# Job-completion signalling on the scalar and vector engines in a hand-synchronised gated cross-attention and mixture-of-experts kernel

A Trainium2 kernel in raw Bass, reviewed for correctness before it was run.

## The reference

~~~python
import numpy as np
import jax
import jax.numpy as jnp
def _softmax(x, axis=-1):
    return jax.nn.softmax(x, axis=axis)
def _gelu(x):
    return jax.nn.gelu(x, approximate=True)
def _silu(x):
    return jax.nn.silu(x)
def _sigmoid(x):
    return jax.nn.sigmoid(x)
def _layernorm(x, axis=-1, eps=1e-05):
    m = jnp.mean(x, axis=axis, keepdims=True)
    v = jnp.var(x, axis=axis, keepdims=True)
    return (x - m) / jnp.sqrt(v + eps)
def _scatter_add(tgt, idx, src, axis=0):
    return tgt.at[idx].add(src)
def _segment_sum(src, seg, n):
    return jax.ops.segment_sum(src, seg, n)
kernel_name = 'mk_flamingo_gated_d1_seqx_r8_fd175f'
def setup_inputs(seed: int=0):
    np.random.seed(seed)
    _w = jnp.asarray
    def _rec_inputs():
        import jax
        import jax.numpy as jnp
        _rk = jax.random.key(seed)
        x = 7.22e-05 + 1 * jax.random.normal(jax.random.fold_in(_rk, 1), (8, 128, 256), jnp.float32)
        _lenS = 128 - jax.random.randint(jax.random.fold_in(_rk, 7), (8,), 0, max(1, 128 // 4) + 1, jnp.int32)
        _lenS2 = 128 - jax.random.randint(jax.random.fold_in(_rk, 8), (8,), 0, max(1, 128 // 4) + 1, jnp.int32)
        _ctx_2048P = jax.random.normal(jax.random.fold_in(_rk, 11), (8, 16, 256), jnp.float32)
        _ctx_2048c = jax.random.dirichlet(jax.random.fold_in(_rk, 511), 0.3 * jnp.ones((16,), jnp.float32), (8, 128))
        _ctx_2048t = jnp.einsum('bsk,bkd->bsd', _ctx_2048c, _ctx_2048P)
        _ctx_2048t = _ctx_2048t * jax.lax.rsqrt(jnp.mean(jnp.square(_ctx_2048t)) + 1e-12) * 0.953939
        ctx_2048 = 4.13588e-05 + 0.999923 * (_ctx_2048t + 0.3 * jax.random.normal(jax.random.fold_in(_rk, 611), (8, 128, 256), jnp.float32))
        _validS = jnp.arange(128)[None, :] < _lenS[:, None]
        _validS2 = jnp.arange(128)[None, :] < _lenS2[:, None]
        _causal = jnp.tril(jnp.ones((128, 128), dtype=bool))
        mask_SxS2_bc0 = jnp.logical_not(jnp.broadcast_to(_validS2[0:1, :], (128, 128)))
        mask_BxS2_bk0 = jnp.logical_not(jnp.broadcast_to(_validS2[:, :], (8, 128)))
        _g = jax.random.normal(jax.random.fold_in(_rk, 9001), (2, 1), jnp.float32)
        _g = jnp.sign(_g) * jnp.maximum(jnp.abs(_g), 1.0) + (_g == 0) * 1.0
        g_xattn = _g[0]
        g_ffn = _g[1]
        return (x, ctx_2048, mask_SxS2_bc0, mask_BxS2_bk0, g_xattn, g_ffn)
    x, ctx_2048, mask_SxS2_bc0, mask_BxS2_bk0, g_xattn, g_ffn = _rec_inputs()
    def _L0_xattn_setup():
        import jax, jax.numpy as jnp
        import numpy as np
        B, LQ, LKV = (4, 128, 128)
        HID, H, G = (256, 32, 8)
        HD = HID // H
        HPG = H // G
        key = jax.random.key(seed)
        ks = jax.random.split(key, 10)
        s = 0.02
        inp = {'X': jax.random.normal(ks[0], (B, LQ, HID), jnp.float32), 'encoder_output': jax.random.normal(ks[1], (B, LKV, HID), jnp.float32), 'causal_mask': jnp.triu(jnp.ones((LQ, LKV), bool), 1), 'padding_mask': jnp.zeros((B, LKV), bool).at[B // 2:, LKV - LKV // 4:].set(True), 'Wq': jax.random.normal(ks[2], (HID, HID), jnp.float32) * s, 'bq': jnp.zeros((HID,), jnp.float32), 'Wk': jax.random.normal(ks[3], (G * HD, HID), jnp.float32) * s, 'bk': jnp.zeros((G * HD,), jnp.float32), 'Wv': jax.random.normal(ks[4], (G * HD, HID), jnp.float32) * s, 'bv': jnp.zeros((G * HD,), jnp.float32), 'Wo': jax.random.normal(ks[5], (HID, HID), jnp.float32) * s, 'bo': jnp.zeros((HID,), jnp.float32)}
        return inp
    _L0_xattn_all = _L0_xattn_setup()
    _L0_xattn_in = {k: v for k, v in _L0_xattn_all.items() if k in ('Wq', 'bq', 'Wk', 'bk', 'Wv', 'bv', 'Wo', 'bo')}
    del _L0_xattn_all
    def _L0_ffn_setup():
        import jax, jax.numpy as jnp
        import numpy as np
        B, T, D, F, E, K = (2, 128, 256, 96, 16, 2)
        key = jax.random.key(seed)
        k0, k1, k2, k3, k4 = jax.random.split(key, 5)
        scale = 0.02
        return {'x': jax.random.normal(k0, (B, T, D), dtype=jnp.float32), 'router_w': jax.random.normal(k1, (D, E), dtype=jnp.float32) * scale, 'gate_w': jax.random.normal(k2, (E, D, F), dtype=jnp.float32) * scale, 'up_w': jax.random.normal(k3, (E, D, F), dtype=jnp.float32) * scale, 'down_w': jax.random.normal(k4, (E, F, D), dtype=jnp.float32) * scale}
    _L0_ffn_all = _L0_ffn_setup()
    _L0_ffn_in = {k: v for k, v in _L0_ffn_all.items() if k in ('router_w', 'gate_w', 'up_w', 'down_w')}
    del _L0_ffn_all
    return {'x': x, 'ctx_2048': ctx_2048, 'mask_SxS2_bc0': mask_SxS2_bc0, 'mask_BxS2_bk0': mask_BxS2_bk0, 'g_xattn': g_xattn, 'g_ffn': g_ffn, 'L0_xattn_Wq': _L0_xattn_in['Wq'], 'L0_xattn_bq': _L0_xattn_in['bq'], 'L0_xattn_Wk': _L0_xattn_in['Wk'], 'L0_xattn_bk': _L0_xattn_in['bk'], 'L0_xattn_Wv': _L0_xattn_in['Wv'], 'L0_xattn_bv': _L0_xattn_in['bv'], 'L0_xattn_Wo': _L0_xattn_in['Wo'], 'L0_xattn_bo': _L0_xattn_in['bo'], 'L0_ffn_router_w': _L0_ffn_in['router_w'], 'L0_ffn_gate_w': _L0_ffn_in['gate_w'], 'L0_ffn_up_w': _L0_ffn_in['up_w'], 'L0_ffn_down_w': _L0_ffn_in['down_w']}
def reference(x, ctx_2048, mask_SxS2_bc0, mask_BxS2_bk0, g_xattn, g_ffn, L0_xattn_Wq, L0_xattn_bq, L0_xattn_Wk, L0_xattn_bk, L0_xattn_Wv, L0_xattn_bv, L0_xattn_Wo, L0_xattn_bo, L0_ffn_router_w, L0_ffn_gate_w, L0_ffn_up_w, L0_ffn_down_w):
    import jax
    import jax.numpy as jnp
    def _L0_xattn_ref(X, encoder_output, causal_mask, padding_mask, Wq, bq, Wk, bk, Wv, bv, Wo, bo):
        import jax, jax.numpy as jnp
        import numpy as np
        B, LQ, LKV = (4, 128, 128)
        HID, H, G = (256, 32, 8)
        HD = HID // H
        HPG = H // G
        b = X.shape[0]
        q = X @ Wq.T + bq
        k = encoder_output @ Wk.T + bk
        v = encoder_output @ Wv.T + bv
        q = q.reshape(b, LQ, G, HPG, HD).transpose(0, 2, 3, 1, 4)
        k = k.reshape(b, LKV, G, HD).transpose(0, 2, 1, 3)
        v = v.reshape(b, LKV, G, HD).transpose(0, 2, 1, 3)
        scores = jnp.einsum('bgrqd,bgkd->bgrqk', q, k) / jnp.sqrt(jnp.float32(HD))
        scores = jnp.where(causal_mask[None, None, None, :, :], -jnp.inf, scores)
        scores = jnp.where(padding_mask[:, None, None, None, :], -jnp.inf, scores)
        w = jax.nn.softmax(scores, axis=-1)
        out = jnp.einsum('bgrqk,bgkd->bgrqd', w, v)
        out = out.reshape(b, H, LQ, HD).transpose(0, 2, 1, 3).reshape(b, LQ, HID)
        return out @ Wo.T + bo
    def _L0_ffn_ref(x, router_w, gate_w, up_w, down_w):
        import jax, jax.numpy as jnp
        import numpy as np
        B, T, D, F, E, K = (2, 128, 256, 96, 16, 2)
        scores = jnp.einsum('btd,de->bte', x, router_w).astype(jnp.float32)
        probs = jax.nn.softmax(scores, axis=-1)
        routing_weights, routing_idx = jax.lax.top_k(probs, K)
        routing_weights = routing_weights / jnp.sum(routing_weights, axis=-1, keepdims=True)
        routing_weights = routing_weights.astype(x.dtype)
        one_hot = jax.nn.one_hot(routing_idx, E, dtype=x.dtype)
        combine = jnp.einsum('btk,btke->bte', routing_weights, one_hot)
        g = jnp.einsum('btd,edf->ebtf', x, gate_w)
        u = jnp.einsum('btd,edf->ebtf', x, up_w)
        h = jax.nn.silu(g) * u
        expert_out = jnp.einsum('ebtf,efd->ebtd', h, down_w)
        out = jnp.einsum('ebtd,bte->btd', expert_out, combine)
        return out
    x = x + jnp.tanh(g_xattn[0]) * _L0_xattn_ref(_layernorm(x, axis=-1), ctx_2048, mask_SxS2_bc0, mask_BxS2_bk0, L0_xattn_Wq, L0_xattn_bq, L0_xattn_Wk, L0_xattn_bk, L0_xattn_Wv, L0_xattn_bv, L0_xattn_Wo, L0_xattn_bo)
    x = x + jnp.tanh(g_ffn[0]) * _L0_ffn_ref(_layernorm(x, axis=-1), L0_ffn_router_w, L0_ffn_gate_w, L0_ffn_up_w, L0_ffn_down_w)
    return x
_drawn_inputs = setup_inputs
def setup_inputs(seed=0):
    import zlib
    import numpy as np
    out = dict(_drawn_inputs(seed))
    spreads = {'L0_xattn_bq': (0.0, 0.8),
     'L0_xattn_bk': (0.0, 0.8),
     'L0_xattn_bv': (0.0, 0.296),
     'L0_xattn_bo': (0.0, 0.1)}
    factors = {'L0_xattn_Wq': 8.0,
     'L0_xattn_Wk': 8.0,
     'L0_ffn_router_w': 8.0,
     'L0_ffn_gate_w': 8.0,
     'L0_ffn_up_w': 8.0,
     'L0_ffn_down_w': 8.0}
    for name, (base, spread) in spreads.items():
        noise = np.random.default_rng([zlib.crc32(name.encode()), seed]).standard_normal(out[name].shape)
        drawn = base * np.exp(spread * noise) if base else spread * noise
        out[name] = jnp.asarray(drawn.astype(out[name].dtype))
    for name, factor in factors.items():
        out[name] = (out[name] * factor).astype(out[name].dtype)
    return out
~~~

## The kernel before

This version failed with a semaphore race:

~~~text
SemaphoreRace: DVE (I-755) increments semaphore 126:job_lo from 9 to 10 and is not ordered after PE (I-1748)'s wait for it >= 8, which can be met by DVE (I-745) (incremented it to 7), DVE (I-748) (incremented it to 8) and also by DVE (I-745) (incremented it to 7) and this update: on hardware the wait may pass after either.
~~~

~~~python
import numpy as np
from contextlib import ExitStack
import concourse.bass as bass
from concourse import mybir
P = 128
NB = 8
L = 128
NT = NB * L
D = 256
DC = D // P
HD = 8
G = 8
R = 4
NQ = 2
TH = NT // NQ
TPH = NB // NQ
E = 16
F = 96
EPS = 1e-5
BIG = float(2 ** 100)
SCALE = 1.0 / float(np.sqrt(np.float32(HD)))
VW = 32
KZ = 3
WR = 3
GU = 2 * DC * F
C_ID, C_GH, C_GL, C_IOTA, C_EPS, C_MH, C_ONE, C_N = 0, 128, 136, 144, 160, 168, 176, 180
F32 = mybir.dt.float32
F32R = mybir.dt.float32r
BF16 = mybir.dt.bfloat16
U8 = mybir.dt.uint8
U32 = mybir.dt.uint32
ALU = mybir.AluOpType
ACT = mybir.ActivationFunctionType
X = mybir.AxisListType.X
def shape_constants():
    c = np.zeros((P, C_N), np.float32)
    p = np.arange(P)[:, None]
    g = np.arange(G)[None, :]
    c[:, C_ID:C_ID + P] = np.eye(P)
    c[:, C_GH:C_GH + G] = (p % 64) // HD == g
    low = (p // HD == g) & (p < 64)
    pick = ((p - 64) % G == g) & (p >= 64) & (p < 64 + 2 * G)
    c[:, C_GL:C_GL + G] = low | pick
    c[:, C_IOTA:C_IOTA + E] = np.arange(E)
    c[:, C_EPS:C_EPS + NB] = EPS
    c[:, C_MH:C_MH + NB] = -0.5
    c[:, C_ONE] = 1.0
    return c
def build(nc, x, ctx_in, m_qk, m_pad, g_x, g_f, Wq, bq, Wk, bk, Wv, bv, Wo, bo, Rw, Gw, Uw, Dw, consts, out):
    es = ExitStack()
    with es:
        def sb(name, shape, dt=F32):
            return es.enter_context(nc.sbuf_tensor(name, shape, dt))
        def sem(name):
            return es.enter_context(nc.semaphore(name))
        cst = sb("cst", [P, C_N])
        ident = cst[:, C_ID:C_ID + P]
        ident_b = sb("ident_b", [P, P], BF16)
        x_sb = sb("x_sb", [P, NB, D])
        xb_sb = sb("xb_sb", [P, NB, D])
        c_sb = sb("c_sb", [P, NB, D])
        xn = sb("xn", [P, NB, D])
        wq_n = sb("wq_n", [P, DC, D])
        wkv_n = sb("wkv_n", [P, D])
        wo_n = sb("wo_n", [P, DC, D])
        wq = [sb(f"wq{i}", [P, DC, R, 2, G, HD], F32R) for i in range(2)]
        wkv = [sb(f"wkv{i}", [P, DC, 192], F32R) for i in range(2)]
        wo = [sb(f"wo{i}", [P, DC, D], F32R) for i in range(2)]
        rw_n = sb("rw_n", [P, DC, E])
        rw = [sb(f"rw{i}", [P, DC, P], F32R) for i in range(2)]
        xT = [sb(f"xT{i}", [P, DC, NT], F32R) for i in range(2)]
        cT = [sb(f"cT{i}", [P, DC, NT], F32R) for i in range(2)]
        brow = sb("brow", [1, 384])
        bperm = sb("bperm", [1, 6 * P])
        bias = sb("bias", [P, 8])
        q1 = sb("q1", [P, R, NT], F32R)
        q2 = sb("q2", [P, R, NT], F32R)
        kh = sb("kh", [P, NT], F32R)
        kl = sb("kl", [P, NT], F32R)
        kzh = sb("kzh", [P, KZ, G, L], F32R)
        kzl = sb("kzl", [P, KZ, G, L], F32R)
        vT = sb("vT", [P, NT])
        vz = sb("vz", [P, NB, G, VW])
        mqk_u = sb("mqk_u", [P, L], U8)
        pad_u = sb("pad_u", [P, NB * L], U8)
        mqk = sb("mqk", [P, L])
        padf = sb("padf", [P, NB * L])
        cmask = sb("cmask", [P, NB, L], BF16)
        bo_b = sb("bo_b", [P, D])
        gate = sb("gate", [P, 2])
        tg = sb("tg", [P, 2])
        stats = sb("stats", [P, NB, 6])
        mv = sb("mv", [P, NB, 2])
        vare = sb("vare", [P, NB])
        rstd = sb("rstd", [P, NB])
        mneg = sb("mneg", [P, R, G])
        mt = sb("mt", [P, R, 80], F32R)
        pT = sb("pT", [P, 2, G // 2, R * L])
        o_sb = sb("o_sb", [P, 2, R * L])
        rden = sb("rden", [P, 2, R, G // 2])
        an = sb("an", [P, G, R, HD])
        aT = [sb(f"aT{i}", [P, DC, L], F32R) for i in range(2)]
        s16 = vT
        sn = sb("sn", [P, NB, E])
        top = sb("top", [P, NB, 8])
        topi = sb("topi", [P, NB, 8], U32)
        topf = sb("topf", [P, NB, 8])
        dif = sb("dif", [P, NB])
        e2 = sb("e2", [P, NB])
        den2 = sb("den2", [P, NB])
        w1 = sb("w1", [P, NB])
        w2 = sb("w2", [P, NB])
        cb1 = sb("cb1", [P, NB, E])
        cb2 = sb("cb2", [P, NB, E])
        comb = sb("comb", [P, NB, E])
        p_flat = pT[:].rearrange("p h j n -> p (h j n)")
        q_flat = q1[:].rearrange("p r n -> p (r n)")
        act_g = p_flat[0:F, 0:2 * TH].rearrange("p (s n) -> p s n", s=2)
        hf_ = p_flat[0:F, 2 * TH:3 * TH]
        hh = q_flat[0:F, 0:2 * TH].rearrange("p (s n) -> p s n", s=2)
        hl = q_flat[0:F, 2 * TH:4 * TH].rearrange("p (s n) -> p s n", s=2)
        zero = sb("zero", [P, 1])
        def gu_view(t):
            return t[:, 0:WR * 2 * DC * F].rearrange("p (s m c f) -> p s m c f", s=WR, m=2, c=DC)
        def d_view(t):
            return t[0:F, WR * 2 * DC * F:WR * (2 * DC * F + D)].rearrange("p (s n) -> p s n", s=WR)
        c_flat = c_sb[:].rearrange("p b d -> p (b d)")
        cT_flat = [t[:].rearrange("p c n -> p (c n)") for t in cT]
        raw_gu, raw_d = gu_view(c_flat), d_view(c_flat)
        w_gu, w_d = [gu_view(t) for t in cT_flat], [d_view(t) for t in cT_flat]
        bank = [es.enter_context(nc.psum_tensor(f"bank{i}", [P, 512], F32)) for i in range(8)]
        d_cst, d_wkv, d_wq, d_wo, d_ctx, d_x, d_b, d_bo, d_mask, d_gate, d_rw = (
            sem(n) for n in ("d_cst", "d_wkv", "d_wq", "d_wo", "d_ctx", "d_x", "d_b", "d_bo", "d_mask", "d_gate", "d_rw"))
        d_raw = [sem(f"d_raw{i}") for i in range(WR)]
        d_out = sem("d_out")
        pool_init = sem("pool_init")
        pool_step = sem("pool_step")
        mask_ok = sem("mask_ok")
        xb_ok = sem("xb_ok")
        kz_ok = sem("kz_ok")
        var_ok = sem("var_ok")
        rstd_ok = sem("rstd_ok")
        xn_ok = sem("xn_ok")
        brow_ok = sem("brow_ok")
        job_done = sem("job_done")
        job_hi = sem("job_hi")
        job_lo = sem("job_lo")
        s_done = sem("s_done")
        max_ok = sem("max_ok")
        m_parts = sem("m_parts")
        e_rows = sem("e_rows")
        st_done = sem("st_done")
        p_done = sem("p_done")
        pv_done = sem("pv_done")
        o_ok = sem("o_ok")
        misc_done = sem("misc_done")
        misc_free = sem("misc_free")
        an_ok = sem("an_ok")
        aT_ok = sem("aT_ok")
        x1_ok = sem("x1_ok")
        vec = sem("vec")
        act = sem("act")
        tg_ok = sem("tg_ok")
        rw_ok = sem("rw_ok")
        dif_ok, e2_ok = sem("dif_ok"), sem("e2_ok")
        w_ok = sem("w_ok")
        g_done = sem("g_done")
        u_done = sem("u_done")
        a_ok = sem("a_ok")
        h_ok = sem("h_ok")
        y_done = sem("y_done")
        y_free = sem("y_free")
        JOBS = ["bias", "wkv", "wq", "wo", "c00", "c01", "c10", "c11", "k0", "v0", "k1", "v1", "vn"]
        for h in range(NQ):
            JOBS += [f"x{h}{c}" for c in range(DC)] + [f"q{h}{r}" for r in range(R)]
        NA = len(JOBS)
        JOBS2 = [f"y{h}{c}" for h in range(NQ) for c in range(DC)] + [f"s{h}" for h in range(NQ)] + ["sn"]
        JOBS += JOBS2
        jn = {n: i for i, n in enumerate(JOBS)}
        def jbank(n):
            return bank[jn[n] % 8]
        def mi(kind, b):
            if kind == "MT":
                return 0 if b == 0 else 5 * (b - 1) + 2
            if b == NB - 1:
                return 5 * b + {"TO0": 1, "TO1": 2, "AT": 3, "WO": 4}[kind]
            return 5 * b + {"TO0": 1, "TO1": 3, "AT": 4, "WO": 5}[kind]
        def mbank(kind, b):
            return bank[6 + mi(kind, b) % 2]
        def toks(t):
            return slice(t * L, (t + 1) * L)
        def half(h):
            return slice(h * TH, (h + 1) * TH)
        block = es.enter_context(nc.Block())
        @block.sync
        def _(sp):
            sp.dma_start(cst[:], consts).then_inc(d_cst, 16)
            sp.dma_start(c_sb[:, 0:TPH, :], ctx_in[0:TPH].rearrange("b p d -> p b d")).then_inc(d_ctx, 16)
            sp.dma_start(wkv_n[0:64, :], Wk).then_inc(d_wkv, 16)
            sp.dma_start(wkv_n[64:128, :], Wv).then_inc(d_wkv, 16)
            sp.dma_start(x_sb[:, 0:TPH, :], x[0:TPH].rearrange("b p d -> p b d")).then_inc(d_x, 16)
            sp.dma_start(wq_n[:], Wq.rearrange("(o p) d -> p o d", p=P)).then_inc(d_wq, 16)
            sp.wait_ge(d_ctx, 16)
            sp.dma_start(c_sb[:, TPH:NB, :], ctx_in[TPH:NB].rearrange("b p d -> p b d")).then_inc(d_ctx, 16)
            sp.wait_ge(d_x, 16)
            sp.dma_start(x_sb[:, TPH:NB, :], x[TPH:NB].rearrange("b p d -> p b d")).then_inc(d_x, 16)
            sp.dma_start(wo_n[:], Wo.rearrange("(o p) d -> p o d", p=P)).then_inc(d_wo, 16)
            sp.dma_start(mqk_u[:], m_qk).then_inc(d_mask, 16)
            sp.dma_start(pad_u[:], m_pad.rearrange("(a b) k -> a (b k)", a=1).to_broadcast([P, NB * L])).then_inc(d_mask, 16)
            sp.dma_start(rw_n[:], Rw.rearrange("(c p) e -> p c e", p=P)).then_inc(d_rw, 16)
            sp.wait_ge(job_done, jn["c11"] + 1)
            for e in range(E):
                if e >= WR:
                    sp.wait_ge(w_ok, e - WR + 1)
                s = e % WR
                sp.dma_start(raw_gu[:, s, 0], Gw[e].rearrange("(c p) f -> p c f", p=P)).then_inc(d_raw[s], 16)
                sp.dma_start(raw_gu[:, s, 1], Uw[e].rearrange("(c p) f -> p c f", p=P)).then_inc(d_raw[s], 16)
                sp.dma_start(raw_d[:, s], Dw[e]).then_inc(d_raw[s], 16)
            for h in range(NQ):
                sp.wait_ge(y_free, (E - 1) * 2 * NQ + 2 * (h + 1))
                sp.dma_start(out[h * TPH:(h + 1) * TPH].rearrange("b p d -> p b d"),
                             x_sb[:, h * TPH:(h + 1) * TPH, :]).then_inc(d_out, 16)
            sp.wait_ge(d_out, 16 * NQ)
        @block.gpsimd
        def _(pool):
            n_own = [0]
            def step(ins):
                n_own[0] += 1
                ins.then_inc(pool_step, 1)
                pool.wait_ge(pool_step, n_own[0])
            pool.memset(zero[:], 0.0)
            pool.memset(bperm[:], 0.0)
            pool.memset(mt[:].bitcast(F32), 0.0)
            pool.memset(kl[:].bitcast(F32), 1.0)
            pool.memset(q2[:].bitcast(F32), 0.0)
            pool.memset(rw[0][:].bitcast(F32), 0.0)
            pool.memset(rw[1][:].bitcast(F32), 0.0)
            pool.memset(vz[:], 0.0).then_inc(pool_init, 1)
            pool.wait_ge(pool_init, 1)
            pool.memset(vz[:, :, :, HD:HD + 1], 1.0).then_inc(pool_init, 1)
            pool.wait_ge(d_cst, 16)
            pool.tensor_copy(ident_b[:], ident).then_inc(pool_init, 1)
            for h in range(NQ):
                t = slice(h * TPH, (h + 1) * TPH)
                pool.wait_ge(var_ok, h + 1)
                step(pool.tensor_tensor(vare[:, t], mv[:, t, 1], cst[:, C_EPS:C_EPS + TPH], ALU.add))
                pool.tensor_tensor(rstd[:, t], vare[:, t], cst[:, C_MH:C_MH + TPH], ALU.pow).then_inc(rstd_ok, 1)
            def separate_keys(b):
                if b >= KZ:
                    pool.wait_ge(st_done, G * (b - KZ + 1))
                s = b % KZ
                for dst, src, col, last in ((kzh, kh, C_GH, False), (kzl, kl, C_GL, True)):
                    ins = pool.tensor_tensor(
                        dst[:, s],
                        src[:, toks(b)].bitcast(F32).unsqueeze(1).to_broadcast([P, G, L]),
                        cst[:, col:col + G].unsqueeze(2).to_broadcast([P, G, L]), ALU.mult)
                    ins.then_inc(kz_ok, 1)
            pool.wait_ge(job_lo, jn["k0"] + 1)
            separate_keys(0)
            pool.wait_ge(vec, 2)
            pool.tensor_tensor(cmask[:], padf[:].rearrange("p (b k) -> p b k", b=NB),
                               mqk[:].unsqueeze(1).to_broadcast([P, NB, L]), ALU.add).then_inc(mask_ok, 1)
            separate_keys(1)
            pool.wait_ge(tg_ok, 1)
            pool.wait_ge(d_bo, 16)
            step(pool.tensor_tensor(bo_b[:], bo_b[:], tg[:, 0:1].to_broadcast([P, D]), ALU.mult))
            pool.wait_ge(d_x, 32)
            pool.tensor_tensor(xb_sb[:], x_sb[:], bo_b[:].unsqueeze(1).to_broadcast([P, NB, D]), ALU.add).then_inc(xb_ok, 1)
            pool.wait_ge(job_lo, jn["k1"] + 1)
            separate_keys(2)
            def split_expert(e):
                s = e % WR
                pool.wait_ge(d_raw[s], 48 * (e // WR + 1))
                if e == 0:
                    pool.wait_ge(job_done, jn["v1"] + 1)
                if e >= WR:
                    pool.wait_ge(y_done, 2 * NQ * (e - WR + 1))
                gu = raw_gu[:, s]
                pool.tensor_tensor(w_gu[0][:, s], gu, zero[:].unsqueeze(2).unsqueeze(3).to_broadcast([P, 2, DC, F]), ALU.add)
                step(pool.tensor_tensor(w_d[0][:, s], raw_d[:, s], zero[0:F].to_broadcast([F, D]), ALU.add))
                pool.tensor_tensor(w_gu[1][:, s], gu, w_gu[0][:, s].bitcast(F32), ALU.subtract)
                pool.tensor_tensor(w_d[1][:, s], raw_d[:, s], w_d[0][:, s].bitcast(F32), ALU.subtract).then_inc(w_ok, 1)
            for b in range(3, NB):
                separate_keys(b)
                if b - 3 < WR:
                    split_expert(b - 3)
            for h in range(NQ):
                t = slice(h * TPH, (h + 1) * TPH)
                pool.wait_ge(var_ok, NQ + h + 1)
                step(pool.tensor_tensor(vare[:, t], mv[:, t, 1], cst[:, C_EPS:C_EPS + TPH], ALU.add))
                pool.tensor_tensor(rstd[:, t], vare[:, t], cst[:, C_MH:C_MH + TPH], ALU.pow).then_inc(rstd_ok, 1)
            for e in range(WR, E):
                split_expert(e)
        @block.scalar
        def _(sc):
            n_own = [0]
            def step(ins):
                n_own[0] += 1
                ins.then_inc(act, 1)
                sc.wait_ge(act, n_own[0])
            sc.dma_start(brow[0:1, 0:256], bq.rearrange("(a n) -> a n", a=1)).then_inc(d_b, 16)
            sc.dma_start(brow[0:1, 256:320], bk.rearrange("(a n) -> a n", a=1)).then_inc(d_b, 16)
            sc.dma_start(brow[0:1, 320:384], bv.rearrange("(a n) -> a n", a=1)).then_inc(d_b, 16)
            sc.dma_start(gate[:, 0:1], g_x.rearrange("(a n) -> a n", a=1).to_broadcast([P, 1])).then_inc(d_gate, 16)
            sc.dma_start(gate[:, 1:2], g_f.rearrange("(a n) -> a n", a=1).to_broadcast([P, 1])).then_inc(d_gate, 16)
            sc.dma_start(bo_b[:], bo.rearrange("(a n) -> a n", a=1).to_broadcast([P, D])).then_inc(d_bo, 16)
            sc.wait_ge(d_gate, 32)
            nc.scalar.activation(tg[:], gate[:], ACT.Tanh).then_inc(tg_ok, 1)
            def job(name):
                sc.wait_ge(job_done, jn[name] + 1)
                ps = jbank(name)
                k = name[0]
                if name == "bias" or name in ("vn", "sn"):
                    return sc.sem_inc(job_hi, 1)
                if name == "wkv":
                    v = ps[:, 0:256].rearrange("p (c n) -> p c n", c=DC)
                    nc.scalar.copy(wkv[0][:, :, 0:64], v[:, :, 0:64])
                    return nc.scalar.copy(wkv[0][:, :, 64:192], v).then_inc(job_hi, 1)
                if name == "wq":
                    for c in range(DC):
                        src = ps[:, c * D:(c + 1) * D].rearrange("p (g r d) -> p r g d", g=G, r=R)
                        for u in range(2):
                            ins = nc.scalar.copy(wq[0][:, c, :, u], src)
                    return ins.then_inc(job_hi, 1)
                if name == "wo":
                    return nc.scalar.copy(wo[0][:], ps[:].rearrange("p (c n) -> p c n", c=DC)).then_inc(job_hi, 1)
                if k in "xcy":
                    h, c = int(name[1]), int(name[2])
                    dst = (cT if k == "c" else xT)[0]
                    return nc.scalar.copy(dst[:, c, half(h)], ps[:]).then_inc(job_hi, 1)
                if k == "k":
                    return nc.scalar.activation(kh[:, half(int(name[1]))], ps[:], ACT.Identity,
                                                bias=bias[:, 4:5]).then_inc(job_hi, 1)
                if k == "v":
                    return nc.scalar.activation(vT[64:128, half(int(name[1]))], ps[64:128, :], ACT.Identity,
                                                bias=bias[64:128, 5:6]).then_inc(job_hi, 1)
                if k == "q":
                    h, r = int(name[1]), int(name[2])
                    nc.scalar.activation(q2[0:64, r, half(h)], ps[0:64, :], ACT.Identity, bias=bias[0:64, r:r + 1])
                    return nc.scalar.activation(q1[:, r, half(h)], ps[:], ACT.Identity,
                                                bias=bias[:, r:r + 1]).then_inc(job_hi, 1)
                if k == "s":
                    return nc.scalar.copy(s16[0:E, half(int(name[1]))], ps[0:E, :]).then_inc(job_hi, 1)
            for name in JOBS[:NA]:
                if name == "k0":
                    sc.wait_ge(job_lo, jn["bias"] + 1)
                job(name)
            def copy_o(b, hf):
                sc.wait_ge(pv_done, 2 * b + hf + 1)
                if b:
                    sc.wait_ge(misc_done, mi(f"TO{hf}", b - 1) + 1)
                nc.scalar.copy(o_sb[:, hf], bank[4 + hf][:]).then_inc(o_ok, 1)
            for b in range(NB):
                for i in range(G):
                    n = G * b + i
                    sc.wait_ge(st_done, n + 1)
                    if b and i % 4 == 0:
                        sc.wait_ge(pv_done, 2 * (b - 1) + i // 4 + 1)
                    nc.scalar.activation(pT[:, i // 4, i % 4, :], bank[2 + n % 2][:], ACT.Exp,
                                         scale=SCALE).then_inc(p_done, 1)
                    if i == 6:
                        copy_o(b, 0)
                copy_o(b, 1)
            for name in JOBS[NA:]:
                job(name)
            sc.wait_ge(dif_ok, 1)
            nc.scalar.activation(e2[:], dif[:], ACT.Exp).then_inc(e2_ok, 1)
            for e in range(E):
                for h in range(NQ):
                    n = NQ * e + h
                    sc.wait_ge(g_done, n + 1)
                    if n >= 2:
                        sc.wait_ge(h_ok, n - 1)
                    nc.scalar.activation(act_g[:, n % 2], bank[n % 2][0:F, :], ACT.Silu).then_inc(a_ok, 1)
        @block.vector
        def _(ve):
            n_own = [0]
            def own(ins):
                n_own[0] += 1
                return ins.then_inc(vec, 1)
            def settle():
                ve.wait_ge(vec, n_own[0])
            def normalise(ln):
                for h in range(NQ):
                    if ln == 0:
                        ve.wait_ge(d_x, 16 * (h + 1))
                    for t in range(h * TPH, (h + 1) * TPH):
                        own(nc.vector.bn_stats(stats[:, t], x_sb[:, t]))
                    settle()
                    for t in range(h * TPH, (h + 1) * TPH):
                        ins = nc.vector.bn_aggr(mv[:, t], stats[:, t])
                    ins.then_inc(var_ok, 1)
                    if h == 0:
                        yield
                for h in range(NQ):
                    ve.wait_ge(rstd_ok, NQ * ln + h + 1)
                    for t in range(h * TPH, (h + 1) * TPH):
                        ins = nc.vector.tensor_scalar(xn[:, t], x_sb[:, t], mv[:, t, 0:1], rstd[:, t:t + 1],
                                                      ALU.subtract, ALU.mult)
                    ins.then_inc(xn_ok, 1)
                yield
            def low(dst, ps, hi, name, bias_col=None):
                if bias_col is None:
                    return nc.vector.tensor_tensor(dst, ps, hi.bitcast(F32), ALU.subtract)
                return nc.vector.scalar_tensor_tensor(dst, ps, bias_col, hi.bitcast(F32), ALU.add, ALU.subtract)
            def job(name):
                ps = jbank(name)
                k = name[0]
                ve.wait_ge(job_hi, jn[name] + 1)
                ve.wait_ge(job_done, jn[name] + 1)
                if name == "bias":
                    ins = nc.vector.tensor_copy(bias[:, 0:6], ps[:, 0:6])
                elif name == "wkv":
                    v = ps[:, 0:256].rearrange("p (c n) -> p c n", c=DC)
                    low(wkv[1][:, :, 0:64], v[:, :, 0:64], wkv[0][:, :, 0:64], name)
                    ins = low(wkv[1][:, :, 64:192], v, wkv[0][:, :, 64:192], name)
                elif name == "wq":
                    for c in range(DC):
                        src = ps[:, c * D:(c + 1) * D].rearrange("p (g r d) -> p r g d", g=G, r=R)
                        for u in range(2):
                            ins = low(wq[1][:, c, :, u], src, wq[0][:, c, :, u], name)
                elif name == "wo":
                    ins = low(wo[1][:], ps[:].rearrange("p (c n) -> p c n", c=DC), wo[0][:], name)
                elif k in "xcy":
                    h, c = int(name[1]), int(name[2])
                    t = cT if k == "c" else xT
                    ins = low(t[1][:, c, half(h)], ps[:], t[0][:, c, half(h)], name)
                elif k == "k":
                    s = half(int(name[1]))
                    if name == "k0":
                        ve.wait_ge(pool_init, 1)
                    ins = low(kl[0:64, s], ps[0:64, :], kh[0:64, s], name, bias[0:64, 4:5])
                elif name == "vn":
                    ve.wait_ge(pool_init, 2)
                    ins = nc.vector.tensor_copy(vz[:, :, :, 0:HD], ps[:].rearrange("p (b g d) -> p b g d", b=NB, g=G))
                elif k == "q":
                    h, r = int(name[1]), int(name[2])
                    ins = low(q1[64:128, r, half(h)], ps[64:128, :], q1[64:128, r, half(h)], name, bias[64:128, r:r + 1])
                elif name == "sn":
                    ins = nc.vector.tensor_copy(sn[:], ps[:, 0:NB * E].rearrange("p (b e) -> p b e", b=NB))
                elif k in "vs":
                    return ve.sem_inc(job_lo, 1)
                return ins.then_inc(job_lo, 1)
            ve.wait_ge(d_b, 48)
            ve.wait_ge(pool_init, 1)
            bp = bperm[0:1, 0:R * P].rearrange("p (r u g d) -> p r u g d", r=R, u=2, g=G)
            for u in range(2):
                nc.vector.tensor_copy(bp[:, :, u], brow[0:1, 0:256].rearrange("p (g r d) -> p r g d", g=G, r=R))
            nc.vector.tensor_copy(bperm[0:1, 512:576], brow[0:1, 256:320])
            nc.vector.tensor_copy(bperm[0:1, 576:640], brow[0:1, 256:320])
            nc.vector.tensor_copy(bperm[0:1, 704:768], brow[0:1, 320:384]).then_inc(brow_ok, 1)
            ve.wait_ge(d_mask, 32)
            own(nc.vector.tensor_scalar(mqk[:], mqk_u[:], -BIG, None, ALU.mult))
            own(nc.vector.tensor_scalar(padf[:], pad_u[:], -BIG, None, ALU.mult))
            ln1 = normalise(0)
            next(ln1)
            ve.wait_ge(d_rw, 16)
            own(nc.vector.tensor_copy(rw[0][:, :, 0:E], rw_n[:]))
            settle()
            own(nc.vector.tensor_tensor(rw[1][:, :, 0:E], rw_n[:], rw[0][:, :, 0:E].bitcast(F32), ALU.subtract))
            for name in JOBS[:jn["c00"]]:
                job(name)
            next(ln1)
            for name in JOBS[jn["c00"]:NA]:
                job(name)
            def row_max(b, i):
                n = G * b + i
                r, hf = i // 2, i % 2
                ve.wait_ge(s_done, n + 1)
                nc.vector.tensor_reduce(mneg[:, r, 4 * hf:4 * hf + 4], bank[n % 2][:].rearrange("p (g k) -> p g k", g=4),
                                        X, ALU.max, negate=True).then_inc(max_ok, 1)
            def max_parts(b):
                ve.wait_ge(max_ok, G * (b + 1))
                if b:
                    ve.wait_ge(misc_done, mi("MT", b - 1) + 1)
                own(nc.vector.tensor_copy(mt[:, :, 64:72], mneg[:]))
                settle()
                nc.vector.tensor_tensor(mt[:, :, 72:80], mneg[:], mt[:, :, 64:72].bitcast(F32), ALU.subtract).then_inc(m_parts, 1)
            def take_max_rows(b):
                ve.wait_ge(misc_done, mi("MT", b) + 1)
                nc.vector.tensor_copy(q2[64:80, :, toks(b)],
                                      mbank("MT", b)[64:80, :].rearrange("p (r q) -> p r q", r=R)).then_inc(misc_free, 1)
            def norm_rows(b, hf):
                n = mi(f"TO{hf}", b)
                ve.wait_ge(misc_done, n + 1)
                v = mbank(f"TO{hf}", b)[:].rearrange("p (r j c) -> p r j c", r=R, c=VW)
                own(nc.vector.reciprocal(rden[:, hf], v[:, :, :, HD]))
                settle()
                if b and hf == 0:
                    ve.wait_ge(misc_done, mi("AT", b - 1) + 1)
                a = an[:, 4 * hf:4 * hf + 4].rearrange("p j r d -> p r j d")
                nc.vector.tensor_tensor(a, v[:, :, :, 0:HD], rden[:, hf].unsqueeze(3).to_broadcast([P, R, 4, HD]),
                                        ALU.mult).then_inc(misc_free, 1)
            def split_aT(b):
                ve.wait_ge(misc_done, mi("AT", b) + 1)
                ps = mbank("AT", b)[:, 0:D].rearrange("p (c q) -> p c q", c=DC)
                if b:
                    ve.wait_ge(misc_done, mi("WO", b - 1) + 1)
                own(nc.vector.tensor_copy(aT[0][:], ps))
                settle()
                nc.vector.tensor_tensor(aT[1][:], ps, aT[0][:].bitcast(F32), ALU.subtract).then_inc(misc_free, 1)
            def residual(b):
                ve.wait_ge(misc_done, mi("WO", b) + 1)
                if b == 0:
                    ve.wait_ge(xb_ok, 1)
                nc.vector.scalar_tensor_tensor(x_sb[:, b], mbank("WO", b)[:, 0:D], tg[:, 0:1], xb_sb[:, b],
                                               ALU.mult, ALU.add).then_inc(misc_free, 1)
            for i in range(G):
                row_max(0, i)
            max_parts(0)
            take_max_rows(0)
            for b in range(NB):
                for i in range(G):
                    if b + 1 < NB:
                        row_max(b + 1, i)
                    if b and i == 0:
                        norm_rows(b - 1, 1)
                    if b and i == 2:
                        split_aT(b - 1)
                    if b and i == 4:
                        residual(b - 1)
                if b + 1 < NB:
                    max_parts(b + 1)
                norm_rows(b, 0)
                if b + 1 < NB:
                    take_max_rows(b + 1)
            norm_rows(NB - 1, 1)
            split_aT(NB - 1)
            residual(NB - 1)
            ve.wait_ge(misc_free, 5 * NB)
            ln2 = normalise(1)
            next(ln2)
            next(ln2)
            for name in JOBS[NA:]:
                job(name)
            ve.wait_ge(job_lo, jn["sn"] + 1)
            for t in range(NB):
                own(nc.vector.max(top[:, t], sn[:, t]))
            settle()
            for t in range(NB):
                own(nc.vector.max_index(topi[:, t], top[:, t], sn[:, t]))
            nc.vector.tensor_tensor(dif[:], top[:, :, 1], top[:, :, 0], ALU.subtract).then_inc(dif_ok, 1)
            settle()
            own(nc.vector.tensor_copy(topf[:, :, 0:2], topi[:, :, 0:2]))
            ve.wait_ge(e2_ok, 1)
            own(nc.vector.tensor_scalar(den2[:], e2[:], 1.0, None, ALU.add))
            settle()
            own(nc.vector.reciprocal(w1[:], den2[:]))
            settle()
            own(nc.vector.tensor_scalar(w1[:], w1[:], tg[:, 1:2], None, ALU.mult))
            settle()
            own(nc.vector.tensor_tensor(w2[:], w1[:], e2[:], ALU.mult))
            settle()
            for t in range(NB):
                iota = cst[:, C_IOTA:C_IOTA + E]
                own(nc.vector.tensor_scalar(cb1[:, t], iota, topf[:, t, 0:1], w1[:, t:t + 1], ALU.is_equal, ALU.mult))
                own(nc.vector.tensor_scalar(cb2[:, t], iota, topf[:, t, 1:2], w2[:, t:t + 1], ALU.is_equal, ALU.mult))
            settle()
            own(nc.vector.tensor_tensor(comb[:], cb1[:], cb2[:], ALU.add))
            settle()
            def hidden(n):
                ve.wait_ge(a_ok, n + 1)
                ve.wait_ge(u_done, n + 1)
                own(nc.vector.tensor_tensor(hf_, act_g[:, n % 2], bank[2 + n % 2][0:F, :], ALU.mult))
                settle()
                if n >= 2:
                    ve.wait_ge(y_done, 2 * (n - 1))
                own(nc.vector.tensor_copy(hh[:, n % 2], hf_))
                settle()
                nc.vector.tensor_tensor(hl[:, n % 2], hf_, hh[:, n % 2].bitcast(F32), ALU.subtract).then_inc(h_ok, 1)
            def add_up(n):
                e, h = n // NQ, n % NQ
                for y in range(2):
                    m = 2 * n + y
                    ve.wait_ge(y_done, m + 1)
                    for u in range(2):
                        t = h * TPH + 2 * y + u
                        ins = nc.vector.scalar_tensor_tensor(x_sb[:, t], bank[4 + m % 4][:, u * D:(u + 1) * D],
                                                             comb[:, t, e:e + 1], x_sb[:, t], ALU.mult, ALU.add)
                    ins.then_inc(y_free, 1)
            for n in range(NQ * E + 1):
                if n < NQ * E:
                    hidden(n)
                if n >= 1:
                    if n >= 1 + NQ:
                        ve.wait_ge(y_free, 2 * (n - NQ))
                    add_up(n - 1)
        @block.tensor
        def _(pe):
            def mm(dst, a, b, start, stop):
                return nc.tensor.matmul(dst, a, b, start=start, stop=stop, skip_group_check=True)
            def three(dst, st, mv_, chunks):
                terms = [(st[0], mv_[0]), (st[0], mv_[1]), (st[1], mv_[0])]
                last = None
                for c in range(chunks):
                    for k, (a, b) in enumerate(terms):
                        last = mm(dst, a(c), b(c), c == 0 and k == 0, c == chunks - 1 and k == 2)
                return last
            def job(name):
                n = jn[name]
                if n >= 8:
                    pe.wait_ge(job_lo, n - 7)
                ps = jbank(name)
                k = name[0]
                if name == "bias":
                    pe.wait_ge(brow_ok, 1)
                    pe.wait_ge(d_cst, 16)
                    for j in range(6):
                        ins = mm(ps[:, j:j + 1], bperm[0:1, j * P:(j + 1) * P], cst[0:1, C_ONE:C_ONE + 1], True, True)
                elif name == "wkv":
                    pe.wait_ge(d_wkv, 32)
                    for c in range(DC):
                        ins = nc.tensor.transpose(ps[:, c * P:(c + 1) * P], wkv_n[:, c * P:(c + 1) * P], ident)
                elif name in ("wq", "wo"):
                    src = wq_n if name == "wq" else wo_n
                    pe.wait_ge(d_wq if name == "wq" else d_wo, 16)
                    for c in range(DC):
                        for o in range(DC):
                            ins = nc.tensor.transpose(ps[:, c * D + o * P:c * D + (o + 1) * P],
                                                      src[:, o, c * P:(c + 1) * P], ident)
                elif k in "xcy":
                    h, c = int(name[1]), int(name[2])
                    if k == "c":
                        pe.wait_ge(d_ctx, 16 * (h + 1))
                    else:
                        pe.wait_ge(xn_ok, (h + 1) + (NQ if k == "y" else 0))
                    src = c_sb if k == "c" else xn
                    for t in range(TPH):
                        ins = nc.tensor.transpose(ps[:, toks(t)], src[:, h * TPH + t, c * P:(c + 1) * P], ident)
                elif name == "vn":
                    pe.wait_ge(job_hi, jn["v1"] + 1)
                    for b in range(NB):
                        ins = nc.tensor.transpose(ps[:, b * 64:(b + 1) * 64], vT[64:128, toks(b)], ident[64:128, 64:128])
                elif k in "kv":
                    h = int(name[1])
                    pe.wait_ge(job_lo, jn[f"c{h}1"] + 1)
                    cols = slice(0, 128) if k == "k" else slice(64, 192)
                    ins = three(ps[:], [lambda c, i=i: wkv[i][:, c, cols] for i in range(2)],
                                [lambda c, i=i: cT[i][:, c, half(h)] for i in range(2)], DC)
                elif k == "q":
                    h, r = int(name[1]), int(name[2])
                    pe.wait_ge(job_lo, jn[f"x{h}1"] + 1)
                    ins = three(ps[:], [lambda c, i=i: wq[i][:, c, r].rearrange("p u g d -> p (u g d)") for i in range(2)],
                                [lambda c, i=i: xT[i][:, c, half(h)] for i in range(2)], DC)
                elif name == "sn":
                    pe.wait_ge(job_hi, jn["s1"] + 1)
                    for t in range(NB):
                        ins = nc.tensor.transpose(ps[:, t * E:(t + 1) * E], s16[0:E, toks(t)], ident[0:E, 0:E])
                elif k == "s":
                    h = int(name[1])
                    pe.wait_ge(job_lo, jn[f"y{h}1"] + 1)
                    ins = three(ps[:], [lambda c, i=i: rw[i][:, c] for i in range(2)],
                                [lambda c, i=i: xT[i][:, c, half(h)] for i in range(2)], DC)
                ins.then_inc(job_done, 1)
            for name in JOBS[:NA]:
                job(name)
            def scores_q(b, i):
                n = G * b + i
                r, hf = i // 2, i % 2
                if n >= 2:
                    pe.wait_ge(max_ok, n - 1)
                if i == 0:
                    pe.wait_ge(kz_ok, 2 * (b + 1))
                s, g4, ps = b % KZ, slice(4 * hf, 4 * hf + 4), bank[n % 2]
                mm(ps[:], q1[:, r, toks(b)], kzh[:, s, g4].rearrange("p g k -> p (g k)"), True, False)
                mm(ps[:], q2[:, r, toks(b)], kzl[:, s, g4].rearrange("p g k -> p (g k)"), False, False)
                mm(ps[:], ident_b[:], cmask[:, b].unsqueeze(1).to_broadcast([P, 4, L]), False, True).then_inc(s_done, 1)
            def scores_k(b, g):
                n = G * b + g
                if n >= 2:
                    pe.wait_ge(p_done, n - 1)
                s, ps = b % KZ, bank[2 + n % 2][:].rearrange("p (r q) -> p r q", r=R)
                mm(ps, kzh[:, s, g], q1[:, :, toks(b)], True, False)
                mm(ps, cmask[:, b], ident_b[:].unsqueeze(1).to_broadcast([P, R, L]), False, False)
                mm(ps, kzl[:, s, g], q2[:, :, toks(b)], False, True).then_inc(st_done, 1)
            def weigh_values(b, hf):
                pe.wait_ge(p_done, G * b + 4 * hf + 4)
                if b:
                    pe.wait_ge(o_ok, 2 * (b - 1) + hf + 1)
                for j in range(4):
                    ins = mm(bank[4 + hf][VW * j:VW * (j + 1), :], vz[:, b, 4 * hf + j], pT[:, hf, j], True, True)
                ins.then_inc(pv_done, 1)
            def misc(kind, b):
                n = mi(kind, b)
                if n >= 2:
                    pe.wait_ge(misc_free, n - 1)
                ps = mbank(kind, b)
                if kind == "MT":
                    pe.wait_ge(m_parts, b + 1)
                    for r in range(R):
                        ins = nc.tensor.transpose(ps[0:80, r * L:(r + 1) * L], mt[:, r].bitcast(F32), ident)
                elif kind in ("TO0", "TO1"):
                    hf = int(kind[2])
                    pe.wait_ge(o_ok, 2 * b + hf + 1)
                    for r in range(R):
                        ins = nc.tensor.transpose(ps[:, r * P:(r + 1) * P], o_sb[:, hf, r * L:(r + 1) * L], ident)
                elif kind == "AT":
                    pe.wait_ge(misc_free, mi("TO1", b) + 1)
                    a = an[:].rearrange("p g r d -> p (g r d)")
                    for c in range(DC):
                        ins = nc.tensor.transpose(ps[:, c * L:(c + 1) * L], a[:, c * P:(c + 1) * P], ident)
                elif kind == "WO":
                    pe.wait_ge(misc_free, mi("AT", b) + 1)
                    ins = three(ps[:, 0:D], [lambda c, i=i: aT[i][:, c] for i in range(2)],
                                [lambda c, i=i: wo[i][:, c] for i in range(2)], DC)
                ins.then_inc(misc_done, 1)
            pe.wait_ge(job_lo, NA)
            pe.wait_ge(mask_ok, 1)
            pe.wait_ge(pool_init, 3)
            for i in range(G):
                scores_q(0, i)
            misc("MT", 0)
            pe.wait_ge(misc_free, 1)
            for b in range(NB):
                for i in range(G):
                    if i == 0:
                        pe.wait_ge(misc_free, mi("MT", b) + 1)
                    scores_k(b, i)
                    if b + 1 < NB:
                        scores_q(b + 1, i)
                    if b and i == 0:
                        misc("TO1", b - 1)
                    if b and i == 2:
                        misc("AT", b - 1)
                    if b and i == 4:
                        misc("WO", b - 1)
                    if i == 5:
                        weigh_values(b, 0)
                misc("TO0", b)
                weigh_values(b, 1)
                if b + 1 < NB:
                    misc("MT", b + 1)
            misc("TO1", NB - 1)
            misc("AT", NB - 1)
            misc("WO", NB - 1)
            pe.wait_ge(misc_free, 5 * NB)
            for name in JOBS[NA:]:
                job(name)
            def up(n):
                e, h = n // NQ, n % NQ
                s = e % WR
                if h == 0:
                    pe.wait_ge(w_ok, e + 1)
                if n == 0:
                    pe.wait_ge(job_lo, len(JOBS))
                if n >= 2:
                    pe.wait_ge(h_ok, n - 1)
                for m, done in ((0, g_done), (1, u_done)):
                    three(bank[2 * m + n % 2][0:F, :], [lambda c, i=i: w_gu[i][:, s, m, c] for i in range(2)],
                          [lambda c, i=i: xT[i][:, c, half(h)] for i in range(2)], DC).then_inc(done, 1)
            def down(n):
                e, h = n // NQ, n % NQ
                s = e % WR
                pe.wait_ge(h_ok, n + 1)
                for y in range(2):
                    m = 2 * n + y
                    if m >= 4:
                        pe.wait_ge(y_free, m - 3)
                    for u in range(2):
                        t = 2 * y + u
                        ins = three(bank[4 + m % 4][:, u * D:(u + 1) * D],
                                    [lambda c, i=i: (hh, hl)[i][:, n % 2, toks(t)] for i in range(2)],
                                    [lambda c, i=i: w_d[i][:, s] for i in range(2)], 1)
                    ins.then_inc(y_done, 1)
            for n in range(NQ * E + 1):
                if n < NQ * E:
                    up(n)
                if n >= 1:
                    down(n - 1)
_INS = ['x', 'ctx_2048', 'mask_SxS2_bc0', 'mask_BxS2_bk0', 'g_xattn', 'g_ffn', 'L0_xattn_Wq', 'L0_xattn_bq',
        'L0_xattn_Wk', 'L0_xattn_bk', 'L0_xattn_Wv', 'L0_xattn_bv', 'L0_xattn_Wo', 'L0_xattn_bo',
        'L0_ffn_router_w', 'L0_ffn_gate_w', 'L0_ffn_up_w', 'L0_ffn_down_w']
def kernel(**inputs):
    import concourse.bacc as _bacc
    from concourse.bass_utils import run_bass_kernel_spmd as _run
    nc = _bacc.Bacc("TRN2", target_bir_lowering=False, num_devices=1)
    arrays, args = {}, []
    for name in _INS:
        a = np.ascontiguousarray(inputs[name])
        if a.dtype == np.bool_:
            a = a.view(np.uint8)
        arrays[f"in_{name}"] = a
        args.append(nc.dram_tensor(f"in_{name}", a.shape, mybir.dt.from_np(a.dtype), kind="ExternalInput").ap())
    c = shape_constants()
    arrays["shape_constants"] = c
    args.append(nc.dram_tensor("shape_constants", c.shape, F32, kind="ExternalInput").ap())
    args.append(nc.dram_tensor("out_0", (NB, L, D), F32, kind="ExternalOutput").ap())
    build(nc, *args)
    r = _run(nc, [arrays], core_ids=[0])
    return r.results[0]["out_0"]
~~~

## The change

The projection pipeline numbers its jobs and hands each PSUM bank from the tensor engine to the scalar engine (high part) and then to the vector engine (low part), using `job_done`, `job_hi` and `job_lo`. Some jobs need no real work on one of these engines, and there the count used to be raised by a bare sequencer increment. The change has a tiny datapath instruction writing a `token` tile carry that increment, so that every count rises in the order in which the engine completes its instructions. The scalar engine now also waits for the constants, because its token copy reads them.

~~~diff
--- before.py
+++ after.py
@@ -119,8 +119,9 @@
         hf_ = p_flat[0:F, 2 * TH:3 * TH]
         hh = q_flat[0:F, 0:2 * TH].rearrange("p (s n) -> p s n", s=2)
         hl = q_flat[0:F, 2 * TH:4 * TH].rearrange("p (s n) -> p s n", s=2)
         zero = sb("zero", [P, 1])
+        token = sb("token", [P, 2])
         def gu_view(t):
             return t[:, 0:WR * 2 * DC * F].rearrange("p (s m c f) -> p s m c f", s=WR, m=2, c=DC)
         def d_view(t):
             return t[0:F, WR * 2 * DC * F:WR * (2 * DC * F + D)].rearrange("p (s n) -> p s n", s=WR)
@@ -303,16 +304,17 @@
             sc.dma_start(brow[0:1, 320:384], bv.rearrange("(a n) -> a n", a=1)).then_inc(d_b, 16)
             sc.dma_start(gate[:, 0:1], g_x.rearrange("(a n) -> a n", a=1).to_broadcast([P, 1])).then_inc(d_gate, 16)
             sc.dma_start(gate[:, 1:2], g_f.rearrange("(a n) -> a n", a=1).to_broadcast([P, 1])).then_inc(d_gate, 16)
             sc.dma_start(bo_b[:], bo.rearrange("(a n) -> a n", a=1).to_broadcast([P, D])).then_inc(d_bo, 16)
+            sc.wait_ge(d_cst, 16)
             sc.wait_ge(d_gate, 32)
             nc.scalar.activation(tg[:], gate[:], ACT.Tanh).then_inc(tg_ok, 1)
             def job(name):
                 sc.wait_ge(job_done, jn[name] + 1)
                 ps = jbank(name)
                 k = name[0]
                 if name == "bias" or name in ("vn", "sn"):
-                    return sc.sem_inc(job_hi, 1)
+                    return nc.scalar.copy(token[:, 0:1], cst[:, C_ONE:C_ONE + 1]).then_inc(job_hi, 1)
                 if name == "wkv":
                     v = ps[:, 0:256].rearrange("p (c n) -> p c n", c=DC)
                     nc.scalar.copy(wkv[0][:, :, 0:64], v[:, :, 0:64])
                     return nc.scalar.copy(wkv[0][:, :, 64:192], v).then_inc(job_hi, 1)
@@ -438,9 +440,9 @@
                     ins = low(q1[64:128, r, half(h)], ps[64:128, :], q1[64:128, r, half(h)], name, bias[64:128, r:r + 1])
                 elif name == "sn":
                     ins = nc.vector.tensor_copy(sn[:], ps[:, 0:NB * E].rearrange("p (b e) -> p b e", b=NB))
                 elif k in "vs":
-                    return ve.sem_inc(job_lo, 1)
+                    return nc.vector.memset(token[:, 1:2], 0.0).then_inc(job_lo, 1)
                 return ins.then_inc(job_lo, 1)
             ve.wait_ge(d_b, 48)
             ve.wait_ge(pool_init, 1)
             bp = bperm[0:1, 0:R * P].rearrange("p (r u g d) -> p r u g d", r=R, u=2, g=G)
~~~

## The check

The check is the build for the chip, then a run in the instruction-level simulator with its race detector on. The run must end, and the outputs must be finite and agree with the reference within bounds. The ways it can end:

A. it passes
B. a data race: two accesses to the same memory (SBUF, PSUM or DRAM) that nothing orders, a PSUM bank conflict among them
C. a semaphore race: a wait that different increments can meet, or an increment or clear that is not ordered with a wait and can change what the wait sees
D. deadlock or hang: instructions wait on each other for ever, whether the build finds the cycle, the simulator stops, or the run times out
E. NaN or inf turns up in an output or on the way
F. wrong values: finite, but they differ from the reference by more than the check allows
G. a read of memory that was never written or still holds another tile's data, or an access out of bounds
H. the build refuses the kernel: no space, an operand or instruction that the hardware rules do not allow, or a check of the builder such as low-precision accumulation
I. the chip stops the program with an error

## The review, before the run

**Changed area.** The reported fault was `ve.sem_inc(job_lo, 1)` for job v0 (index 9), which could overtake the datapath increments of c11 and k0. The PSUM page of the Trainium skill says the same: a sequencer instruction does not wait for earlier engine work, so the increment belongs on an engine instruction.

The message gives useful evidence. k0's increment from 8 to 9 is a DVE datapath update, and it is equally unordered with PE's `>= 8` wait, yet it was not flagged. Completions within one engine therefore count as ordered. Both `sem_inc` calls are gone. `job_hi` now has only ACT instructions behind it, `job_lo` only DVE instructions, and `job_done` only PE instructions.

**Counts.** There are 32 jobs: NA is 25, then y00 to y11, s0, s1, sn. Each raises each of the three semaphores once. PE's `job_lo >= n - 7` frees bank `n % 8`. For v and s jobs the memset is issued only after `ve.wait_ge(job_hi, ...)`, so ACT's read of the bank is over.

**Token.** ACT writes column 0 and DVE writes column 1, so the bytes are disjoint. Nothing reads the tile. ACT reads `cst` after `sc.wait_ge(d_cst, 16)`. ACT's writes for bias, vn and sn are ordered through DVE and PE.

DVE's writes for v0 and v1, and for s0 and s1, have no semaphore between them. PE's v1 waits only for `job_lo >= 8`. They are same-engine write-after-write on an in-order engine, safe if the detector treats stores as it treats completions. `hf_` has a similar same-engine write-after-read, from `hl(n)` to `hidden(n+1)`. These places deserve the least trust.

**Space.** Named SBUF tensors come to about 208.9 kB per partition against about 212,800 bytes usable. The token adds 8 bytes.

**Attention.**
- `mi` gives 0 to 39. PE's issue order and DVE's `misc_free` order both match it, up to `5 * NB`.
- Key slots: `separate_keys(b)` waits `st_done >= 8(b-2)`, after the last reader of slot `b % 3`. `scores_q(b)` precedes `scores_k(b)` on PE.
- `q2[64:80]` is zero during `scores_q(b)` and is rewritten only after MT(b). `scores_k(b)` waits for `misc_free >= mi("MT", b) + 1`.
- `pT` is rewritten after `pv_done`, `o_sb` after TO, `an` after AT, and `aT` after WO.
- The copy_o / exp 7 / `weigh_values` chain has no cycle: `weigh_values(b,0)` is issued at i == 5, before ACT needs it.

**Experts.**
- `raw_*` overlays `c_sb` after `job_done >= 8`. `w_*` overlays `cT` after `job_done >= 12`, when v1 has finished.
- `d_raw[s]` waits for 48 per round, and the next round is issued only after `w_ok`. No wait can mix rounds.
- Expert e waits `y_done >= 4(e-2)`, so the slot is free.
- Up banks wait `h_ok >= n-1`. Down banks wait `y_free >= m-3`. `hh` and `hl` wait `y_done >= 2(n-1)`.
- `add_up` waits for its own read-modify-write two trips back. The final `y_free` is 64, and SP waits for 62 and 64.
- Transition: PE waits `misc_free >= 40` before the y jobs and `job_lo >= 32` before `up(0)`, so old bank readers have finished.

**Uninitialised reads.** `rw` padding, `mt[0:64]`, `bperm[640:704]`, `kl[64:128]`, `q2[64:128]` and `vz` columns 9 to 31 are all memset.

**PSUM flags.** The second `start=True` in a down bank clears bits, not data, and the first group is already complete.

**Numerics.** The projections and expert matmuls use a three-term split. Scores omit only low times low. At least 96 keys stay valid, so the row maximum is finite. Masked scores near -2^100 or -2^101 give exp 0. The weight `1/(1+exp(l2-l1))` equals the renormalised top-2 probability. A near tie in routing is a small residual risk.

**Deadlock.** The new ACT wait depends only on SP's first DMA. Pool, DVE and PE orders were walked through `var_ok`, `rstd_ok` and `kz_ok` without a cycle.

Chances: A 0.76, B 0.09, C 0.04, D 0.03, E 0.01, F 0.04, G 0.01, H 0.01, I 0.01.

Forecast: A

## The result

The version failed with a data race.

~~~text
RaceCondition: Single-core race (core 0)
WRITE(token) without proper synchronization with prior op WRITE(token) which is DVE instruction #47, but this WRITE is only synchronized with DVE instructions through #45.
Prior Instruction I-756 : DVE Memset wait:S[job_done]>=10 out=[dt.float32@token_set+1:[[2, 128], [1, 1]]] mode=Const constant=0  update:S[job_lo]++1
Current Instruction I-762 : DVE Memset wait:S[job_done]>=12 out=[dt.float32@token_set+1:[[2, 128], [1, 1]]] mode=Const constant=0  update:S[job_lo]++1
~~~

## The repair

A later version passed the same check. Against the failing version:

~~~diff
--- before.py
+++ after.py
@@ -120,7 +120,7 @@
         hh = q_flat[0:F, 0:2 * TH].rearrange("p (s n) -> p s n", s=2)
         hl = q_flat[0:F, 2 * TH:4 * TH].rearrange("p (s n) -> p s n", s=2)
         zero = sb("zero", [P, 1])
-        token = sb("token", [P, 2])
+        token = sb("token", [P, 2 * 40])
         def gu_view(t):
             return t[:, 0:WR * 2 * DC * F].rearrange("p (s m c f) -> p s m c f", s=WR, m=2, c=DC)
         def d_view(t):
@@ -313,7 +313,7 @@
                 ps = jbank(name)
                 k = name[0]
                 if name == "bias" or name in ("vn", "sn"):
-                    return nc.scalar.copy(token[:, 0:1], cst[:, C_ONE:C_ONE + 1]).then_inc(job_hi, 1)
+                    return nc.scalar.copy(token[:, 2 * jn[name]:2 * jn[name] + 1], cst[:, C_ONE:C_ONE + 1]).then_inc(job_hi, 1)
                 if name == "wkv":
                     v = ps[:, 0:256].rearrange("p (c n) -> p c n", c=DC)
                     nc.scalar.copy(wkv[0][:, :, 0:64], v[:, :, 0:64])
@@ -441,7 +441,7 @@
                 elif name == "sn":
                     ins = nc.vector.tensor_copy(sn[:], ps[:, 0:NB * E].rearrange("p (b e) -> p b e", b=NB))
                 elif k in "vs":
-                    return nc.vector.memset(token[:, 1:2], 0.0).then_inc(job_lo, 1)
+                    return nc.vector.memset(token[:, 2 * jn[name] + 1:2 * jn[name] + 2], 0.0).then_inc(job_lo, 1)
                 return ins.then_inc(job_lo, 1)
             ve.wait_ge(d_b, 48)
             ve.wait_ge(pool_init, 1)
@@ -563,6 +563,8 @@
             def hidden(n):
                 ve.wait_ge(a_ok, n + 1)
                 ve.wait_ge(u_done, n + 1)
+                if n:
+                    ve.wait_ge(h_ok, n)
                 own(nc.vector.tensor_tensor(hf_, act_g[:, n % 2], bank[2 + n % 2][0:F, :], ALU.mult))
                 settle()
                 if n >= 2:
~~~

## Which parts matter

Each of these was run through the same check:

- the repair without its part at lines 316 to 316 (from `return nc.scalar.copy(token[:, 0:1], cst[:, C_ONE:C_ONE + 1]).then_inc`) of the failing version: passed the check
- only the part of the repair at lines 316 to 316 (from `return nc.scalar.copy(token[:, 0:1], cst[:, C_ONE:C_ONE + 1]).then_inc`) of the failing version: was refused by the build ("IndexError: slice (Some(24), Some(25), None) for dimension 1 is out of range [0, 2] for [128, 2] /   line 790, in kernel: build(nc, *args) /   line 295, in build: @block.scalar")
- only the part of the repair at lines 444 to 444 (from `return nc.vector.memset(token[:, 1:2], 0.0).then_inc(job_lo, 1)`) of the failing version: was refused by the build ("IndexError: slice (Some(19), Some(20), None) for dimension 1 is out of range [0, 2] for [128, 2] /   line 790, in kernel: build(nc, *args) /   line 377, in build: @block.vector")
- the repair without its part at lines 123 to 123 (from `token = sb("token", [P, 2])`) of the failing version: was refused by the build ("IndexError: slice (Some(24), Some(25), None) for dimension 1 is out of range [0, 2] for [128, 2] /   line 792, in kernel: build(nc, *args) /   line 295, in build: @block.scalar")
- the repair without its part at lines 566 to 566 (from `own(nc.vector.tensor_tensor(hf_, act_g[:, n % 2], bank[2 + n % 2][0:F,`) of the failing version: failed with a data race ("RaceCondition: Single-core race (core 0) / WRITE(pT) without proper synchronization with prior op READ(pT) which is DVE instruction #279, but this WRITE is only synchronized with DVE instructions through #278. / Prior Instruction I-1218 : DVE TensorTensor wait:S[vec]>=92 out=[dt.float32r@q1_set+1024:[[4096, 96], [1, 512]]] in=[dt.float32@pT_set+1024:[[4096, 96], [1, 512]], dt.float32@q1_set:[[4096, 96], [1, 512]]] op=AluOpType.subtract  update:S[h_ok]++1")
- only the part of the repair at lines 123 to 123 (from `token = sb("token", [P, 2])`) of the failing version: failed with a data race, as before

## Why

The diff gave the placeholder increments a real store, and two of those stores go to the same bytes with no wait that orders them. The line is `return nc.vector.memset(token[:, 1:2], 0.0).then_inc(job_lo, 1)`. It runs for every job whose name starts with v or s, apart from vn and sn, which take earlier branches.

The job list numbers c11 as 7, k0 as 8, v0 as 9, k1 as 10 and v1 as 11. `ve.wait_ge(job_done, jn[name] + 1)` therefore waits for 10 in v0 and 12 in v1. Those are the two Memsets in the message, both on `token_set+1`.

The write in v1 needs proof that the write in v0 has finished. The only proof available comes through PE. PE's v1 job waits `pe.wait_ge(job_lo, jn[f"c{h}1"] + 1)`, which is 8 for h = 1; its bank wait, `n - 7`, asks only for 4. A `job_lo` of 8 proves DVE work up to job c11.

Jobs c11, k0 and v0 issue one DVE instruction each. If v0's memset is #47, then k0 is #46 and c11 is #45. That agrees with "only synchronized with DVE instructions through #45". DVE never waits for `job_lo` at 10 before v1. Program order on DVE did not count for the checker as ordering these two writes.

By the same count s0 and s1 are exposed. PE's s1 waits for `job_lo` 29, and s0 is the job that raises it to 30. The run stopped before reaching them.

Two parts of the repair work together on this. `token = sb("token", [P, 2 * 40])` widens the tile, and the vector line writes column `2 * jn[name] + 1`, so no two jobs share bytes. The highest column used is 62, which ACT writes for sn (job 31), so 80 columns are enough. Widening alone raced as before. The vector line alone was refused by the build, because column 19 does not fit a tile two wide. The overlap is removed rather than ordered, and that is a proper cure for a tile nobody reads. The increment still rides on a datapath instruction.

The scalar line's new column is not needed: the repair without it passed. ACT's three writes to column 0 were already ordered through `job_hi`, `job_lo` and `job_done`.

The `h_ok` wait in `hidden` cures a second, separate race, present before the diff and never reached. `hl` reads `hf_` and signals `h_ok`, while `settle()` covers only `vec`. The prior instruction waits for `vec` 92. Counting the `own` calls gives 90 up to `comb`, 91 for `hf_` and 92 for `hh`, so that instruction is `hl` of trip 0.

The next DVE step is trip 1's write of `hf_`, which has proof only through #278, the `hh` copy. PE's `up(1)` has no `h_ok` wait to supply more. The added `ve.wait_ge(h_ok, n)` waits for exactly `hl(n-1)`. Without that part the repair failed with this race.

The evidence includes no run of the repair lacking only the vector line, and none that orders the `token` writes by a wait.

## On a chip

The `token` race could do no harm to values: both writes store 0.0 and, in the code, nothing reads the tile. For `hf_`, the Trainium skill's VectorE page measures stale same-engine reads after writes without a semaphore, but it gives no measurement of a later instruction's write overtaking an earlier instruction's read, so harm there is not settled.

## The review in hindsight

The review found both places and still forecast a pass. It wrote "DVE's writes for v0 and v1, and for s0 and s1, have no semaphore between them. PE's v1 waits only for `job_lo >= 8`", and it named `hf_` as a same-engine write-after-read. It called the `token` writes "safe if the detector treats stores as it treats completions" and, though it said that these places deserve the least trust, gave B only 0.09.

The unchecked step was carrying a fact about increments over to memory. The earlier message suggested that datapath increments of one engine count as ordered among themselves. It said nothing about two stores to the same bytes.

The code argued the other way. Pool's two overlapping memsets of `vz` are separated by `pool.wait_ge(pool_init, 1)`, which is a same-engine write after write. `max_parts` waits on `max_ok`, which DVE itself raises. `add_up` is preceded by `ve.wait_ge(y_free, 2 * (n - NQ))`, which the review listed as a wait for the engine's own read-modify-write. A kernel that puts semaphores between dependent steps of Pool and of DVE does not rely on their issue order, and the two places without one were the ones to forecast on.

The reading of the semaphore fault, and the finding that ACT's token writes are ordered, were right. The run without the scalar part confirms the latter.

## What to carry to other kernels

When a bare increment is replaced by a small instruction that carries it, treat its dummy output as a real buffer: list every write to it and find the wait that proves the previous one finished, or give each write its own bytes. Here the race detector did not accept program order on the vector engine, neither for a write after a write nor for a write after a read. On the vector engine, ordered increments with no wait or drain between their instructions are no evidence of ordered memory accesses. For scratch reused on every trip, check that a wait before the next write, direct or through another engine, proves that the last reader has finished.
